# A change to a kernel

A Trainium2 kernel in raw Bass. Each change is traced through the code before it is run; then its result is given, and at the end why.

## The inputs

The reference program's inputs, by name, type and shape:

~~~text
x: float32 [3125, 256]
src: int32 [50000]
dst: int32 [50000]
edge_type_20: int32 [50000]
edge_type_8: int32 [50000]
edge_weight1: float32 [50000, 1]
node_type_4: int32 [3125]
L0_gnn_weight: float32 [20, 256, 256]
L1_gnn_W: float32 [256, 256]
L1_gnn_M: float32 [256, 256]
L2_gnn_k_linears: float32 [4, 256, 256]
L2_gnn_q_linears: float32 [4, 256, 256]
L2_gnn_v_linears: float32 [4, 256, 256]
L2_gnn_a_linears: float32 [4, 256, 256]
L2_gnn_relation_att: float32 [8, 4, 64, 64]
L2_gnn_relation_msg: float32 [8, 4, 64, 64]
L2_gnn_relation_pri: float32 [8, 4]
L2_gnn_skip: float32 [4]
L3_gnn_W: float32 [2, 256, 256]
L3_gnn_b: float32 [2, 256]
L3_gnn_resW: float32 [256, 256]
L3_gnn_resb: float32 [256]
~~~

## The kernel

This version passes the check below. Parts that the changes do not touch are left out, as marked.

~~~python
from contextlib import ExitStack
import concourse.bass as bass
from concourse import mybir
F32 = mybir.dt.float32
I32 = mybir.dt.int32
BF16 = mybir.dt.bfloat16
I16 = mybir.dt.int16
U16 = mybir.dt.uint16
ALU = mybir.AluOpType
ACT = mybir.ActivationFunctionType
AX = mybir.AxisListType
P = 128
NODES = 3125
EDGES = 50000
D = 256
# ... lines 16 to 22 left out
NT = -(-NODES // P)
# ... lines 24 to 31 left out
WINDOWS = NT + 1
# ... lines 33 to 49 left out
def sems(ctx, nc, stage, *names):
    return [ctx.enter_context(nc.semaphore(f"{stage}_{n}")) for n in names]
def bank(m, b, lo, hi):
    return m.ps[:, b, lo:hi]
def constants(nc, m):
    with ExitStack() as ctx:
        made, used = sems(ctx, nc, "const", "made", "used")
        m.spent = [made, used]
        block = ctx.enter_context(nc.Block())
        @block.gpsimd
        def _(pool):
            nc.gpsimd.iota(m.iota_i[:, :], [[1, P]], base=0, channel_multiplier=0).then_inc(made, 1)
            nc.gpsimd.iota(m.iota_p[:, :], [[1, 1]], base=0, channel_multiplier=1).then_inc(made, 1)
        @block.vector
        def _(dve):
            dve.wait_ge(made, 2)
            nc.vector.tensor_copy(m.cols[:, :], m.iota_i[:, :]).then_inc(used, 1)
            nc.vector.tensor_copy(m.rowid[:, :], m.iota_p[:, :]).then_inc(used, 1)
            nc.vector.memset(m.ones[:, :], 1.0).then_inc(used, 1)
            nc.vector.memset(m.eps[:, :], EPS).then_inc(used, 1)
            dve.wait_ge(used, 2)
            nc.vector.tensor_scalar(m.ident[:, :], m.cols[:, :], m.rowid[:, :], None, ALU.is_equal)
            nc.vector.tensor_scalar(m.lower[:, :], m.cols[:, :], m.rowid[:, :], None, ALU.is_gt)
class NodeSort:
    def __init__(self, ctx, nc, m, a):
# ... lines 75 to 84 left out
        (self.zeroed, self.types_in, self.counted, self.totals, self.grouped, self.spread) = sems(
            ctx, nc, "node", "zeroed", "types_in", "counted", "totals", "grouped", "spread")
        m.spent += [self.zeroed, self.types_in, self.counted, self.totals, self.grouped, self.spread]
# ... lines 88 to 139 left out
        first, after, held, base, skew, jump = (self.edge_f[:, k, :] for k in range(6))
# ... lines 141 to 172 left out
def sort_and_relation_table(nc, m, a):
    with ExitStack() as ctx:
# ... lines 175 to 201 left out
        (inputs, edges_in, x_in, x_zero, w_in, chain, counted, totals, weighed, placed, slots_ready,
         rec_zero, rec_ready, xs_ready, turned, xt_ready, product, emptied) = sems(
# ... lines 204 to 208 left out
        stored = sems(ctx, nc, "sort", "stored0", "stored1")
        m.spent += (inputs, edges_in, x_in, x_zero, w_in, chain, counted, totals, weighed, placed, slots_ready,
                      rec_zero, rec_ready, xs_ready, turned, xt_ready, product, emptied,
                      *stored)
        block = ctx.enter_context(nc.Block())
# ... lines 214 to 221 left out
        def _(sp):
            sp.dma_start(dst_i[:, :], a.dst).then_inc(edges_in, 16)
            sp.dma_start(src_i[:, :], a.src).then_inc(inputs, 16)
            sp.dma_start(r20_i[:, :], a.rel20).then_inc(inputs, 16)
            sp.dma_start(r8_i[:, :], a.rel8).then_inc(inputs, 16)
            sp.dma_start(weight[:, :], a.weight).then_inc(inputs, 16)
            nodes.sync(sp)
            sp.wait_ge(x_zero, 1)
            sp.dma_start(m.x[:, 0:NT - 1, :], a.x[0:(NT - 1) * P, :].rearrange("(t p) d -> p t d", p=P)).then_inc(x_in, 16)
            sp.dma_start(m.x[0:LAST, NT - 1, :], a.x[(NT - 1) * P:NODES, :]).then_inc(x_in, 16)
            for r in range(RELS20):
                sp.dma_start(w20[:, :, r * D:(r + 1) * D], a.w20[r].rearrange("(k p) d -> p k d", p=P)).then_inc(w_in, 16)
            def store(t, h):
                sp.dma_start(table[t * P:(t + 1) * P, h * half:(h + 1) * half], tb[:, h, :]).then_inc(stored[h], 16)
            for t in range(NT):
                for h in (0, 1):
                    sp.wait_ge(emptied, t * GROUPS20 + (h + 1) * HG)
                    store(t, h)
            sent = [sum(min(BURST, EJ - g * BURST) for g in range(b, -(-EJ // BURST), 2)) for b in (0, 1)]
            for h in (0, 1):
                sp.wait_ge(stored[h], 16 * NT)
                sp.wait_ge(scattered[h], 16 * sent[h])
        @block.gpsimd
        def _(pool):
            nc.gpsimd.memset(rec[:, :, :], 0.0).then_inc(rec_zero, 1)
            pool.wait_ge(rec_ready, 5)
            pool.wait_ge(slots_ready, 1)
            for j in range(EJ):
                b = j // BURST % 2
                if j % BURST == 0 and j >= 2 * BURST:
                    pool.wait_ge(scattered[b], 16 * bursts_before(j)[b])
                pool.indirect_dma_start(
                    out=m.records, out_offset=bass.IndirectOffsetOnAxis(ap=slots[:, j:j + 1], axis=0),
                    in_=rec[:, j, :], in_offset=None).then_inc(scattered[b], 16)
        @block.scalar
        def _(act):
# ... lines 258 to 267 left out
            def node_tile(t, first, last):
# ... lines 269 to 275 left out
                for g in range(GROUPS20):
                    if not first and g % HG == 0:
                        act.wait_ge(stored[g // HG], t * 16)
# ... lines 279 to 314 left out
        def _(dve):
# ... lines 316 to 362 left out
            W = WINDOWS
# ... lines 364 to 402 left out
def clear_spent(sp, m):
    for s in m.spent:
        sp.sem_clear(s)
    m.spent = []
def reload_records(nc, m):
    with ExitStack() as ctx:
        back, blank = sems(ctx, nc, "sorted", "records_back", "blank")
        block = ctx.enter_context(nc.Block())
        @block.sync
        def _(sp):
            clear_spent(sp, m)
            m.spent += [back, blank]
            sp.dma_start(m.rec[:, 0:USED, :], m.records.rearrange("(p t) f -> p t f", p=P)).then_inc(back, 16)
        @block.vector
        def _(dve):
            nc.vector.memset(m.rec[:, USED:TILES, :], 0.0).then_inc(blank, 1)
            dve.wait_ge(blank, 1)
            nc.vector.memset(m.rec[:, USED:TILES, F_DST], NO_DST).then_inc(blank, 1)
        @block.scalar
        def _(act):
            act.wait_ge(blank, 2)
            act.wait_ge(back, 16)
            for k, field in enumerate((F_ROW20, F_SRC)):
                nc.scalar.activation(m.rows_i[:, k, :], m.rec[:, :, field], ACT.Copy)
ROWS20, ROWS1, ROWS8 = range(3)
I_SLOT, I_NEED, I_WIN = range(3)
def edge_buffers(ctx, nc, m, stage):
    m.g = ctx.enter_context(nc.sbuf_tensor(f"{stage}_g", [P, 2 * RING, ACCW], F32))
    m.onehot = ctx.enter_context(nc.sbuf_tensor(f"{stage}_onehot", [P, 2 * UNROLL, P], F32))
    m.arrived, m.released = sems(ctx, nc, stage, "arrived", "released")
    m.spent += [m.arrived, m.released]
# ... lines 434 to 496 left out
class ItemColumns:
    PARTS = [(b, min(P, TILES - b * P)) for b in range(-(-TILES // P))]
    def __init__(self, ctx, nc, m):
# ... lines 500 to 502 left out
        self.turned, self.copied, self.placed, self.picks, self.found, self.lowered, self.ready = sems(
            ctx, nc, "columns", "turned", "copied", "placed", "picks", "found", "lowered", "ready")
        m.spent += [self.turned, self.copied, self.placed, self.picks, self.found, self.lowered, self.ready]
# ... lines 506 to 535 left out
    def vector(self, dve):
        m, nc = self.m, self.nc
        nc.vector.tensor_scalar(m.tile_key[:, :], m.rec[:, :, F_DST], float(P), m.rowid[:, :], ALU.mult, ALU.add)
        nc.vector.memset(m.dst_s[:, USED:TILES], NO_DST)
        dve.wait_ge(self.placed, 1)
        for b, n in self.PARTS:
            ins = nc.vector.tensor_scalar(m.pick[0:n, b, :], m.ps[0:n, 6, 0:2 * ITEMS], float(-b * P), m.rowid[0:n, :],
                                          ALU.add, ALU.is_equal)
        ins.then_inc(self.picks, 1)
        dve.wait_ge(self.found, 1)
        dve.wait_ge(self.lowered, 1)
        nc.vector.tensor_tensor(m.near[:, :], bank(m, 4, 0, 2 * ITEMS), m.low[:, :], ALU.subtract).then_inc(self.ready, 1)
        dve.wait_ge(self.ready, 2)
class TileSort:
    def __init__(self, ctx, nc, m, stage, first, count):
# ... lines 551 to 555 left out
        self.spread, self.ranked, self.permed, self.settled, self.kept = sems(
            ctx, nc, stage, "key_spread", "ranked", "permed", "settled", "settled_kept")
        m.spent += [self.spread, self.ranked, self.permed, self.settled, self.kept]
# ... lines 559 to 573 left out
    def vector(self, dve, i):
        m, nc = self.m, self.nc
        if i < self.count:
            t = self.first + i
            dve.wait_ge(self.spread, i + 1)
            if i >= 4:
                dve.wait_ge(self.permed, i - 3)
            if i >= 2:
                dve.wait_ge(self.ranked, i - 1)
            nc.vector.tensor_scalar(self.junk[:, i % 2, :], bank(m, self.SPREAD[i % 3], 0, P), m.tile_key[:, t:t + 1], 0.0,
                                    ALU.is_lt, ALU.add, accum_out=self.rank[:, i % 4:i % 4 + 1]).then_inc(self.ranked, 1)
        k = i - 1
        if 0 <= k < self.count:
            dve.wait_ge(self.ranked, k + 1)
            if k >= 4:
                dve.wait_ge(self.settled, k - 3)
            nc.vector.tensor_scalar(self.perm[:, k % 4, :], m.cols[:, :], self.rank[:, k % 4:k % 4 + 1], None,
                                    ALU.is_equal).then_inc(self.permed, 1)
# ... lines 592 to 598 left out
class SortedColumns:
    PART = 2 * ITEMS // 4
    TURN, FIND, MOVE, TURN_BACK, REPEAT = 180, 184, 187, 190, 190
    def __init__(self, ctx, nc, m, sorter):
# ... lines 603 to 606 left out
        self.turned, self.copied, self.found, self.moved, self.rows_turned, self.rows_copied, self.stored = sems(
            ctx, nc, "sorted_cols", "turned", "copied", "found", "moved", "rows_turned", "rows_copied", "stored")
        m.spent += [self.turned, self.copied, self.found, self.moved, self.rows_turned, self.rows_copied, self.stored]
# ... lines 610 to 628 left out
    def vector(self, dve, i):
        m, nc = self.m, self.nc
        if i == self.MOVE:
            dve.wait_ge(self.found, 1)
            nc.vector.tensor_tensor(m.near_s[:, :], bank(m, 5, 0, 2 * ITEMS), m.low[:, :], ALU.subtract).then_inc(self.moved, 1)
        if i == self.REPEAT:
            dve.wait_ge(self.moved, 1)
            nc.vector.tensor_copy(m.near_rep[:, :].rearrange("p (c h) -> p c h", h=HEADS),
                                  m.near_s[:, :].rearrange("p (c o) -> p c o", o=1).to_broadcast([P, 2 * ITEMS, HEADS]))
    def scalar(self, act):
# ... lines 639 to 650 left out
        for b in range(4):
            nc.scalar.dma_start(m.dst_rows[b * n * P:(b + 1) * n * P].rearrange("(t e) -> t e", e=P),
                                self.rows[0:n, b, :]).then_inc(self.stored, 16)
        act.wait_ge(self.stored, 64)
class SelfTerm:
    EVERY, AFTER, BANK = 6, 3, 3
    def __init__(self, ctx, nc, m, stage, weight, bias):
        self.nc, self.m, self.weight, self.bias = nc, m, weight, bias
        self.w = ctx.enter_context(nc.sbuf_tensor(f"{stage}_self_w", [P, 2, D], F32))
        self.weights_in, self.product, self.kept = sems(ctx, nc, stage, "self_weights_in", "self_product", "self_kept")
        m.spent += [self.weights_in, self.product, self.kept]
# ... lines 662 to 676 left out
    def vector(self, dve, i):
        t = self.tile(i - 1)
        if t is not None:
            m, nc = self.m, self.nc
            dve.wait_ge(self.product, t + 1)
            if self.bias is None:
                nc.vector.tensor_copy(m.q[:, t, :], bank(m, self.BANK, 0, D)).then_inc(self.kept, 1)
            else:
                nc.vector.tensor_tensor(m.q[:, t, :], self.bias, bank(m, self.BANK, 0, D), ALU.add).then_inc(self.kept, 1)
def aggregate_edges(nc, m, stage, table, rows, weighted=False, count=False, first=False, sorts=None, own=None, bias=None):
    BANKS = 3
    width = D + 1 if count else D
    with ExitStack() as ctx:
        edge_buffers(ctx, nc, m, stage)
        multiplied, onehot_ready, added, blank = sems(ctx, nc, stage, "multiplied", "onehot_ready", "added", "blank")
        m.spent += [multiplied, onehot_ready, added, blank]
        before = ItemColumns(ctx, nc, m) if first else None
# ... lines 694 to 696 left out
        block = ctx.enter_context(nc.Block())
        @block.gpsimd
        def _(pool):
            gather_all(pool, m, table, rows)
        @block.sync
        def _(sp):
            if self_term:
                self_term.load(sp)
            relay_pairs(sp, m, multiplied, UNROLL)
        @block.scalar
        def _(act):
            if before:
                before.scalar(act)
            if sorter:
                sorter.scalar(act)
            if columns:
                columns.scalar(act)
# ... lines 714 to 747 left out
        def _(dve):
            if before:
                before.vector(dve)
            if first:
                nc.vector.memset(m.acc[:, :, :], 0.0).then_inc(blank, 1)
# ... lines 753 to 770 left out
            def add(i):
                acc = window(m.acc, regs.win(i), 0, width)
                dve.wait_ge(multiplied, i + (UNROLL + 1))
                dve.wait_ge(added, i + UNROLL)
                nc.vector.tensor_tensor(acc, acc, bank(m, i % BANKS, 0, width), ALU.add).then_inc(added, 1)
# ... lines 776 to 788 left out
def attention_scores(nc, m):
# ... lines 790 to 792 left out
    with ExitStack() as ctx:
# ... lines 794 to 809 left out
        (spread_ready, q_spread, multiplied, scored, zeroed, near_turned, near_copied, stepped, gapped, score_turned,
         run_ready, top_ready, top_turned, topx_ready, apart_ready, onehot_ready, best_spread, absent_ready, best_ready,
         maxed) = sems(
# ... lines 813 to 815 left out
        loaded = sems(ctx, nc, "score", *(f"loaded{k}" for k in range(SPREADS // 2)))
        m.spent += [spread_ready, q_spread, multiplied, scored, zeroed, near_turned, near_copied, stepped, gapped,
                    score_turned, run_ready, top_ready, top_turned, topx_ready, apart_ready, onehot_ready, best_spread,
                    absent_ready, best_ready, maxed, *loaded]
        block = ctx.enter_context(nc.Block())
# ... lines 821 to 827 left out
        def _(sp):
            relay_pairs(sp, m, multiplied, UNROLL)
        @block.gpsimd
        def _(pool):
            gather_all(pool, m, m.table8k[0:ROWS * RELS8, :], ROWS8)
# ... lines 833 to 883 left out
        def _(act):
# ... lines 885 to 887 left out
            for i in range(total):
# ... lines 889 to 917 left out
                if 0 <= k < ITEMS:
                    s = k % UNROLL
                    act.wait_ge(apart_ready, k + 1)
                    nc.scalar.activation(m.onehot[:, 2 * s:2 * s + 2, :], apart[:, s, :, :], ACT.Relu, bias=m.ones[:, 0:1],
# ... lines 922 to 1014 left out
def attention_sum(nc, m):
    with ExitStack() as ctx:
# ... lines 1017 to 1023 left out
        (spread_ready, onehot_ready, max_spread, diff_ready, exp_ready, by_act, by_dve, multiplied, added) = sems(
            ctx, nc, "sum", "spread_ready", "onehot_ready", "max_spread", "diff_ready", "exp_ready",
            "by_act", "by_dve", "multiplied", "added")
        loaded = sems(ctx, nc, "sum", *(f"loaded{k}" for k in range(SPREADS // 2)))
        block = ctx.enter_context(nc.Block())
        ACT_HEADS = (2, 3)
        @block.sync
        def _(sp):
            relay_pairs(sp, m, multiplied, UNROLL)
        @block.gpsimd
        def _(pool):
            gather_all(pool, m, m.table8v[0:ROWS * RELS8, :], ROWS8)
# ... lines 1036 to 1085 left out
        def _(dve):
# ... lines 1087 to 1117 left out
            def add(i):
                acc = window(m.acc, regs.win(i))
                dve.wait_ge(multiplied, i + (UNROLL + 1))
                dve.wait_ge(added, i + UNROLL)
                nc.vector.tensor_tensor(acc, acc, bank(m, 4 + i % UNROLL, 0, ACCW), ALU.add).then_inc(added, 1)
# ... lines 1123 to 1133 left out
def layer_norm(nc, m, stage, prepare, out):
    with ExitStack() as ctx:
        chain, stats_ready, root_ready = sems(ctx, nc, stage, "norm_chain", "norm_stats", "norm_root")
        m.spent += [chain, stats_ready, root_ready]
        block = ctx.enter_context(nc.Block())
        @block.vector
        def _(dve):
            steps = [0]
            def step(ins):
                steps[0] += 1
                ins.then_inc(chain, 1)
                dve.wait_ge(chain, steps[0])
            prepare(step)
            for t in range(NT):
                step_or_none = nc.vector.bn_stats(m.stats[:, t, :], m.acc[:, t, 0:D])
            step(step_or_none)
            for t in range(NT):
                last = nc.vector.bn_aggr(m.mv[:, t, :], m.stats[:, t, :])
            last.then_inc(stats_ready, 1)
            dve.wait_ge(root_ready, 1)
            step(nc.vector.reciprocal(m.rstd[:, :], m.std[:, :]))
            for t in range(NT):
                nc.vector.tensor_scalar(out[:, t, 0:D], m.acc[:, t, 0:D], m.mv[:, t, 0:1], m.rstd[:, t:t + 1],
                                        ALU.subtract, ALU.mult)
        @block.scalar
        def _(act):
            act.wait_ge(stats_ready, 1)
            nc.scalar.activation(m.std[:, :], m.mv[:, :, 1], ACT.Sqrt, bias=m.eps[:, :], scale=1.0).then_inc(root_ready, 1)
class TileNorm:
    def __init__(self, ctx, nc, m, stage):
        self.nc, self.m = nc, m
        self.summed, self.stats_ready, self.merged, self.rooted, self.inverted, self.normed = sems(
            ctx, nc, stage, "norm_summed", "norm_stats", "norm_merged", "norm_rooted", "norm_inverted", "normed")
        m.spent += [self.summed, self.stats_ready, self.merged, self.rooted, self.inverted, self.normed]
    def gather_stats(self, dve, t):
        if 0 <= t < NT:
            dve.wait_ge(self.summed, t + 1)
            self.nc.vector.bn_stats(self.m.stats[:, t, :], self.m.acc[:, t, 0:D]).then_inc(self.stats_ready, 1)
# ... lines 1172 to 1175 left out
    def root(self, act, t):
        if 0 <= t < NT:
            act.wait_ge(self.merged, t + 1)
            self.nc.scalar.activation(self.m.std[:, t:t + 1], self.m.mv[:, t, 1:2], ACT.Sqrt, bias=self.m.eps[:, :],
                                      scale=1.0).then_inc(self.rooted, 1)
# ... lines 1181 to 1184 left out
    def norm(self, dve, t, out):
        if 0 <= t < NT:
            dve.wait_ge(self.inverted, t + 1)
            self.nc.vector.tensor_scalar(out[:, t, 0:D], self.m.acc[:, t, 0:D], self.m.mv[:, t, 0:1],
                                         self.m.rstd[:, t:t + 1], ALU.subtract, ALU.mult).then_inc(self.normed, 1)
    def vector(self, dve, i, out):
        self.norm(dve, i - 5, out)
        self.invert(dve, i - 4)
        self.merge(dve, i - 2)
        self.gather_stats(dve, i - 1)
class Projection:
    SLOTS = 4
    def __init__(self, ctx, nc, m, stage, weight, table, scale, turns, products):
# ... lines 1198 to 1202 left out
        self.weights_in, self.turned, self.xt_ready, self.product, self.tb_ready = sems(
            ctx, nc, stage, "weights_in", "turned", "xt_ready", "product", "tb_ready")
        self.stored = sems(ctx, nc, stage, *(f"stored{k}" for k in range(self.SLOTS)))
        m.spent += [self.weights_in, self.turned, self.xt_ready, self.product, self.tb_ready, *self.stored]
    def load(self, sp):
        sp.dma_start(self.w[:, :, :], self.weight.rearrange("(k p) d -> p k d", p=P)).then_inc(self.weights_in, 16)
    def store(self, sp, t):
        sp.wait_ge(self.tb_ready, t + 1)
        sp.dma_start(self.table[t * P:(t + 1) * P, :], self.tb[:, t % self.SLOTS, :]).then_inc(self.stored[t % self.SLOTS], 16)
    def stored_all(self, sp):
        for k in range(self.SLOTS):
            sp.wait_ge(self.stored[k], 16 * len(range(k, NT, self.SLOTS)))
# ... lines 1215 to 1218 left out
                pe.wait_ge(self.xt_ready, t - len(self.turns) + 1)
            for k in (0, 1):
                mm = pe.transpose(bank(self.m, self.turns[t % len(self.turns)], k * P, (k + 1) * P),
                                  src[:, t, k * P:(k + 1) * P], self.m.ident[:, :])
            mm.then_inc(self.turned, 1)
    def keep_turned(self, act, t):
        if 0 <= t < NT:
            act.wait_ge(self.turned, t + 1)
            self.nc.scalar.activation(self.m.xt[:, t, :, :], bank(self.m, self.turns[t % len(self.turns)], 0, D)
                                      .rearrange("p (k n) -> p k n", k=2), ACT.Copy).then_inc(self.xt_ready, 1)
    def multiply(self, pe, t):
        if 0 <= t < NT:
            if t == 0:
                pe.wait_ge(self.weights_in, 16)
            pe.wait_ge(self.xt_ready, t + 1)
            if t >= len(self.products):
                pe.wait_ge(self.tb_ready, t - len(self.products) + 1)
            for k in (0, 1):
                mm = pe.matmul(bank(self.m, self.products[t % len(self.products)], 0, D), self.m.xt[:, t, k, :],
                               self.w[:, k, :], start=(k == 0), stop=(k == 1))
            mm.then_inc(self.product, 1)
    def to_rows(self, act, t, kept=None):
        if 0 <= t < NT:
            if t >= self.SLOTS:
                act.wait_ge(self.stored[t % self.SLOTS], 16 * (t // self.SLOTS))
                if kept is not None:
                    act.wait_ge(kept, t - self.SLOTS + 1)
            act.wait_ge(self.product, t + 1)
            rows = bank(self.m, self.products[t % len(self.products)], 0, D)
            if self.scale is None:
                ins = self.nc.scalar.activation(self.tb[:, t % self.SLOTS, :], rows, ACT.Copy)
            else:
                ins = self.nc.scalar.activation(self.tb[:, t % self.SLOTS, :], rows, ACT.Copy, scale=self.scale[:, t:t + 1])
            ins.then_inc(self.tb_ready, 1)
def first_layer_nodes(nc, m, a):
    with ExitStack() as ctx:
        norm = TileNorm(ctx, nc, m, "rel")
        rows = Projection(ctx, nc, m, "conv", a.m1, m.table1, None, (0, 1, 2), (3, 4, 5))
        marks_back, = sems(ctx, nc, "marks", "marks_back")
        m.spent += [marks_back]
        block = ctx.enter_context(nc.Block())
# ... lines 1260 to 1265 stand in the diff
        @block.sync
        def _(sp):
            rows.load(sp)
            for t in range(NT):
                rows.store(sp, t)
            sp.wait_ge(m.marked, 16 * NT)
            with nc.allow_non_contiguous_dma(reason="two numbers per node"):
                sp.dma_start(m.marks[:, :, :], m.sorted_marks.rearrange("(t p) f -> p t f", p=P)).then_inc(marks_back, 16)
            rows.stored_all(sp)
            sp.wait_ge(marks_back, 16)
        @block.tensor
        def _(pe):
            for i in range(NT + 1):
                rows.turn(pe, i, m.x, norm.normed)
                rows.multiply(pe, i - 1)
        @block.scalar
        def _(act):
            for i in range(NT + 9):
                norm.root(act, i - 3)
                rows.keep_turned(act, i - 6)
# ... lines 1286 to 1296 stand in the diff
                                                   ALU.add).then_inc(norm.summed, 1)
            nc.vector.memset(m.acc[:, NT, :], 0.0)
def hidden_nodes(nc, m, a, h):
    with ExitStack() as ctx:
        rows = Projection(ctx, nc, m, "gcn1", a.w3[1], m.table1, m.dis, (0, 1, 2), (3, 4, 5))
        summed, cut, kept = sems(ctx, nc, "gcn1", "summed", "cut", "kept")
        m.spent += [summed, cut, kept]
        block = ctx.enter_context(nc.Block())
        @block.sync
        def _(sp):
            rows.load(sp)
            for t in range(NT):
                rows.store(sp, t)
            rows.stored_all(sp)
        @block.tensor
        def _(pe):
            for i in range(NT + 1):
                rows.turn(pe, i, h, cut)
                rows.multiply(pe, i - 1)
        @block.scalar
        def _(act):
            for i in range(NT + 2):
                rows.keep_turned(act, i)
                rows.to_rows(act, i - 2, kept)
        @block.vector
        def _(dve):
            for i in range(NT + 4):
                if i < NT:
                    nc.vector.scalar_tensor_tensor(h[:, i, :], m.acc[:, i, 0:D], m.dis[:, i:i + 1], m.q[:, i, :], ALU.mult,
                                                   ALU.add).then_inc(summed, 1)
                if 1 <= i <= NT:
                    dve.wait_ge(summed, i)
                    nc.vector.tensor_scalar(h[:, i - 1, :], h[:, i - 1, :], 0.0, None, ALU.max).then_inc(cut, 1)
                t = i - 4
                if 0 <= t < NT:
                    dve.wait_ge(rows.tb_ready, t + 1)
                    nc.vector.tensor_copy(m.acc[:, t, 0:D], rows.tb[:, t % rows.SLOTS, :]).then_inc(kept, 1)
# ... lines 1334 to 1341 stand in the diff
            for t in range(NT):
                n = min(P, NODES - t * P)
                sp.wait_ge(norm.normed, t + 1)
                sp.dma_start(out[t * P:t * P + n, :], h[0:n, t, :]).then_inc(stored, 16)
            sp.wait_ge(stored, 16 * NT)
# ... lines 1347 to 1361 stand in the diff
def attention_tables(nc, m, a):
    with ExitStack() as ctx:
        def sb(name, shape, dt=F32):
            return ctx.enter_context(nc.sbuf_tensor(name, shape, dt))
        w = sb("w_kvq", [P, 2, NTYPES, 3 * D])
        xs = sb("xs5", [P, NT, D])
        xc = sb("xc5", [P, 2, D])
        xt = sb("xt5", [P, 2, 2, P])
        kv = sb("kv5", [P, 2, 2 * D])
        kvt = sb("kvt5", [P, 2, 4, P])
        qs = sb("qs5", [P, 2, D])
        rel = sb("rel", [P, 2, 2, RELS8 * DK])
        att = sb("att", [DK, 2, RELS8, P])
        pri = sb("pri", [P, RELS8 * HEADS])
        tb = sb("tb5", [P, 2, RELS8, D])
        flat = sb("flat5", [NT, 2, P])
        into = sb("into5", [P, 4, GROUPS])
        into_i = sb("into_i", [P, GROUPS], I32)
        norm = TileNorm(ctx, nc, m, "conv")
        (weights_in, rel_in, chain, dis_summed, dis_rooted, joined, back0, back1, back2, back3, back4, marks_turned,
         marks_flat, marks_found, into_ready, rel_ready, picked, turned, xt_ready, typed, kv_ready, q_ready, kv_turned, kvt_ready,
         product, even, odd, att_turned, q_stored) = sems(
            ctx, nc, "att", "weights_in", "rel_in", "chain", "dis_summed", "dis_rooted", "joined", "back0", "back1",
            "back2", "back3", "back4", "marks_turned", "marks_flat", "marks_found", "into_ready", "rel_ready", "picked", "turned",
            "xt_ready", "typed", "kv_ready", "q_ready", "kv_turned", "kvt_ready", "product", "even", "odd", "att_turned",
            "q_stored")
        placed, stored, q_slots = m.placed, m.stored, m.q_slots
        back = [back0, back1, back2, back3, back4]
        m.spent += [weights_in, rel_in, chain, dis_summed, dis_rooted, joined, *back, marks_turned, marks_flat,
                    marks_found, into_ready, rel_ready, picked, turned, xt_ready, typed, kv_ready, q_ready, kv_turned, kvt_ready,
                    product, even, odd, att_turned, q_stored]
        block = ctx.enter_context(nc.Block())
        tables = [m.table8k.rearrange("(n r) d -> n (r d)", r=RELS8), m.table8v.rearrange("(n r) d -> n (r d)", r=RELS8)]
        PART = NT // 5
        G = GROUPS
        @block.sync
        def _(sp):
            for j, src in enumerate((a.k_lin, a.v_lin, a.q_lin)):
                for ty in range(NTYPES):
                    sp.dma_start(w[:, :, ty, j * D:(j + 1) * D], src[ty].rearrange("(k p) d -> p k d", p=P)).then_inc(weights_in, 16)
            for h in range(HEADS):
                o = (h % 2) * DK
                sp.dma_start(att[:, h // 2, :, o:o + DK], a.rel_att[:, h, :, :].rearrange("r d e -> d r e")).then_inc(rel_in, 16)
                sp.dma_start(rel[o:o + DK, 1, h // 2, :].rearrange("p (r e) -> p r e", r=RELS8),
                             a.rel_msg[:, h, :, :].rearrange("r d e -> d r e")).then_inc(rel_in, 16)
            sp.dma_start(pri[:, :], a.pri.rearrange("(o r) h -> o (r h)", o=1).to_broadcast([P, RELS8 * HEADS])).then_inc(rel_in, 16)
            for k, v in enumerate((a.b[0], a.b[1], a.resb)):
                sp.dma_start(m.bias[:, k, :], v.rearrange("(o n) -> o n", o=1).to_broadcast([P, D])).then_inc(m.bias_in, 16)
            sp.wait_ge(placed, 16 * NT)
            for part in range(5):
                sp.dma_start(xs[:, part * PART:(part + 1) * PART, :], m.sorted_x[part * PART * P:(part + 1) * PART * P, :]
                             .rearrange("(t p) d -> p t d", p=P)).then_inc(back[part], 16)
            for b in (0, 1):
                sp.wait_ge(q_slots[b], 16 * (G // 2))
            sp.dma_start(m.q[:, 0:NT, :], m.q_rows[0:ROWS, :].rearrange("(t p) d -> p t d", p=P)).then_inc(q_stored, 16)
            sp.wait_ge(q_stored, 16)
            for j in (0, 1):
                sp.wait_ge(stored[j], 16 * G)
            sp.wait_ge(m.bias_in, 48)
        @block.gpsimd
# ... lines 1422 to 1427 stand in the diff
            pool.wait_ge(into_ready, 1)
            for i in range(G):
                where = bass.IndirectOffsetOnAxis(ap=into_i[:, i:i + 1], axis=0)
                pool.wait_ge(q_ready, i + 1)
                pool.indirect_dma_start(out=m.q_rows, out_offset=where, in_=qs[:, i % 2, :],
                                        in_offset=None).then_inc(q_slots[i % 2], 16)
                for j in (0, 1):
                    pool.wait_ge(even, 4 * i + 2 * j + 2)
                    pool.wait_ge(odd, 4 * i + 2 * j + 2)
                    pool.indirect_dma_start(out=tables[j], out_offset=where,
                                            in_=tb[:, j, :, :].rearrange("p r d -> p (r d)"),
                                            in_offset=None).then_inc(stored[j], 16)
        @block.tensor
        def _(pe):
            for f in (0, 1):
                mm = pe.transpose(m.ps[0:NT, 0, f * P:(f + 1) * P], m.marks[:, :, f], m.ident[:, :])
            mm.then_inc(marks_turned, 1)
            pe.wait_ge(rel_in, 16 * 9)
            for hh in (0, 1):
                for r in range(RELS8):
                    mm = pe.transpose(bank(m, 4 + hh, r * DK, (r + 1) * DK), att[:, hh, r, :], m.ident[0:DK, 0:DK])
            mm.then_inc(att_turned, 1)
            pe.wait_ge(marks_flat, 1)
            for f in (0, 1):
                mm = pe.matmul(bank(m, 1, f * G, (f + 1) * G), flat[:, f, :], m.group_pick[0:NT, :], start=True, stop=True)
            mm.then_inc(marks_found, 1)
            regs = [pe.alloc_register(f"group_kind{k}") for k in range(3)]
            def load(i):
                pe.load([regs[i % 3]], m.groups[0:1, i, 1:2])
            def turn(i):
                pe.wait_ge(picked, i + 1)
                if i >= 1:
                    pe.wait_ge(xt_ready, i)
                for k in (0, 1):
                    mm = pe.transpose(bank(m, 0, k * P, (k + 1) * P), xc[:, i % 2, k * P:(k + 1) * P], m.ident[:, :])
                mm.then_inc(turned, 1)
            def by_type(i):
                kind = pe.snap(regs[i % 3], min_val=0, max_val=NTYPES - 1)
                pe.wait_ge(xt_ready, i + 1)
                if i >= 1:
                    pe.wait_ge(kv_ready, i)
                    pe.wait_ge(q_ready, i)
# ... lines 1470 to 1510 left out
        def to_table(eng, copy, i, half, done):
            for g in range(half, 8, 2):
                j, h = g // HEADS, g % HEADS
                if i >= 1:
                    eng.wait_ge(stored[j], i * 16)
# ... lines 1516 to 1518 left out
        def _(act):
# ... lines 1520 to 1522 left out
            act.wait_ge(marks_turned, 1)
            copy(flat[:, :, :], m.ps[0:NT, 0, 0:2 * P].rearrange("p (f n) -> p f n", f=2)).then_inc(marks_flat, 1)
            for t in range(NT):
                norm.root(act, t)
            regs = [act.alloc_register(f"group_tile{k}") for k in range(3)]
            def load(i):
                if i < G:
                    act.load([regs[i % 3]], m.groups[0:1, i, 0:1])
            def pick(i):
                if i < G:
                    if i >= 2:
                        act.wait_ge(turned, i - 1)
                    copy(xc[:, i % 2, :], window(xs, act.snap(regs[i % 3], min_val=0, max_val=NT - 1))).then_inc(picked, 1)
            for i in range(3):
                load(i)
            for b in range(5):
                act.wait_ge(back[b], 16)
            pick(0)
            pick(1)
            for i in range(G):
                pick(i + 2)
                load(i + 3)
                act.wait_ge(typed, i + 1)
                if i >= 2:
                    act.wait_ge(kv_turned, i - 1)
                copy(kv[:, i % 2, :], bank(m, 1, 0, 512)).then_inc(kv_ready, 1)
                act.wait_ge(kv_turned, i + 1)
                if i >= 2:
                    act.wait_ge(product, 8 * (i - 1))
                copy(kvt[:, i % 2, :, :], bank(m, 3, 0, 512).rearrange("p (c n) -> p c n", c=4)).then_inc(kvt_ready, 1)
                to_table(act, copy, i, 1, odd)
            for r in regs:
                act.free_register(r)
        @block.vector
        def _(dve):
            steps = [0]
            def step(ins):
                steps[0] += 1
                ins.then_inc(chain, 1)
                dve.wait_ge(chain, steps[0])
            nc.vector.tensor_scalar(m.dis[:, :], m.acc[:, 0:NT, D], 1.0, None, ALU.add).then_inc(dis_summed, 1)
# ... lines 1564 to 1573 stand in the diff
                                                   ALU.add).then_inc(norm.summed, 1)
# ... lines 1575 to 1581 stand in the diff
            nc.vector.reciprocal(m.dis[:, :], m.dis[:, :])
            dve.wait_ge(marks_found, 1)
            found = bank(m, 1, 0, 2 * G)
            step(nc.vector.tensor_scalar(into[:, 3, :], m.cols[:, 0:G], float(P), m.rowid[:, :], ALU.mult, ALU.add))
            step(nc.vector.scalar_tensor_tensor(into[:, 0, :], found[:, 0:G], -float(ROWS), into[:, 3, :], ALU.add, ALU.subtract))
            step(nc.vector.tensor_tensor(into[:, 1, :], found[:, G:2 * G], m.group_kind[:, :], ALU.is_equal))
            step(nc.vector.tensor_tensor(into[:, 2, :], into[:, 0, :], into[:, 1, :], ALU.mult))
            nc.vector.scalar_tensor_tensor(into_i[:, :], into[:, 2, :], float(ROWS), into[:, 3, :], ALU.add,
                                           ALU.add).then_inc(into_ready, 1)
            dve.wait_ge(rel_in, 16 * 9)
            step(nc.vector.tensor_scalar(pri[:, :], pri[:, :], 1.0 / SQRT_DK, None, ALU.mult))
            dve.wait_ge(att_turned, 1)
            for h in range(HEADS):
                o = (h % 2) * DK
                view = lambda v: v.rearrange("p (r e) -> p r e", r=RELS8)
                by = pri[o:o + DK, :].rearrange("p (r h) -> p r h", h=HEADS)[:, :, h:h + 1].to_broadcast([DK, RELS8, DK])
                ins = nc.vector.tensor_tensor(view(rel[o:o + DK, 0, h // 2, :]), by,
                                              view(m.ps[o:o + DK, 4 + h // 2, 0:512]), ALU.mult)
            ins.then_inc(rel_ready, 1)
            def columns(i):
                dve.wait_ge(turned, i + 1)
                if i >= 2:
                    dve.wait_ge(typed, i - 1)
                nc.vector.tensor_copy(xt[:, i % 2, :, :], bank(m, 0, 0, D).rearrange("p (k n) -> p k n", k=2)).then_inc(xt_ready, 1)
            columns(0)
            columns(1)
            for i in range(G):
                dve.wait_ge(typed, i + 1)
                if i >= 2:
                    dve.wait_ge(q_slots[i % 2], 16 * (i // 2))
                nc.vector.tensor_copy(qs[:, i % 2, :], bank(m, 2, 0, D)).then_inc(q_ready, 1)
                if i + 2 < G:
                    columns(i + 2)
                to_table(dve, nc.vector.tensor_copy, i, 0, even)
def attention_output(nc, m, a):
    with ExitStack() as ctx:
        def sb(name, shape, dt=F32):
            return ctx.enter_context(nc.sbuf_tensor(name, shape, dt))
        w = sb("w_a", [P, 2, NTYPES * D])
        xt = sb("xt8", [P, 2, 2, P])
        rden = sb("rden", [P, NT, HEADS])
# ... lines 1623 to 1627 left out
        weights_in, small_in, types_zero, chain, exp_ready, divided, turned, xt_ready, product, emptied, own, kept = sems(
            ctx, nc, "out", "weights_in", "small_in", "types_zero", "chain", "exp_ready", "divided", "turned", "xt_ready",
            "product", "emptied", "own", "kept")
        m.spent += [weights_in, small_in, types_zero, chain, exp_ready, divided, turned, xt_ready, product, emptied, own, kept]
        norm = TileNorm(ctx, nc, m, "att")
        rows = Projection(ctx, nc, m, "gcn0", a.w3[0], m.table1, m.dis, (6,), (7,))
        block = ctx.enter_context(nc.Block())
        @block.sync
        def _(sp):
            sp.dma_start(skip[:, :], a.skip.rearrange("(o n) -> o n", o=1).to_broadcast([P, NTYPES])).then_inc(small_in, 16)
            sp.wait_ge(types_zero, 1)
            with nc.allow_non_contiguous_dma(reason="a node per partition"):
                sp.dma_start(types_i[:, 0:NT - 1], a.node_type[0:(NT - 1) * P].rearrange("(t p) -> p t", p=P)).then_inc(small_in, 16)
                sp.dma_start(types_i[0:LAST, NT - 1:NT], a.node_type[(NT - 1) * P:NODES].rearrange("(p o) -> p o", o=1)).then_inc(small_in, 16)
            for ty in range(NTYPES):
                sp.dma_start(w[:, :, ty * D:(ty + 1) * D], a.a_lin[ty].rearrange("(k p) d -> p k d", p=P)).then_inc(weights_in, 16)
            rows.load(sp)
            for t in range(NT):
                rows.store(sp, t)
            rows.stored_all(sp)
        @block.tensor
        def _(pe):
            pe.wait_ge(weights_in, 16 * NTYPES)
            def turn(t):
# ... lines 1652 to 1654 left out
                for k in (0, 1):
                    mm = pe.transpose(bank(m, t % 2, k * P, (k + 1) * P), m.acc[:, t, k * P:(k + 1) * P], m.ident[:, :])
# ... lines 1657 to 1667 left out
            for i in range(NT + 4):
# ... lines 1669 to 1673 left out
                rows.turn(pe, i - 3, m.x, norm.normed)
        @block.scalar
        def _(act):
            act.wait_ge(small_in, 48)
            nc.scalar.activation(gate[:, :], skip[:, :], ACT.Exp, scale=-1.0).then_inc(exp_ready, 1)
            for i in range(NT + 6):
                if i < NT:
                    act.wait_ge(turned, i + 1)
                    if i >= 2:
                        act.wait_ge(product, i - 1)
                    nc.scalar.activation(xt[:, i % 2, :, :], bank(m, i % 2, 0, D).rearrange("p (k n) -> p k n", k=2),
                                         ACT.Copy).then_inc(xt_ready, 1)
                norm.root(act, i - 2)
                rows.keep_turned(act, i - 4)
                rows.to_rows(act, i - 5, kept)
        @block.vector
        def _(dve):
# ... lines 1691 to 1696 left out
            step(nc.vector.tensor_scalar(rden[:, :, :], m.acc[:, 0:NT, D:ACCW], 1e-30, None, ALU.max))
            step(nc.vector.reciprocal(rden[:, :, :], rden[:, :, :]))
            def divide(t):
                v = m.acc[:, t, 0:D].rearrange("p (h d) -> p h d", d=DK)
                nc.vector.tensor_tensor(v, v, rden[:, t, :].rearrange("p (h o) -> p h o", o=1).to_broadcast([P, HEADS, DK]),
                                        ALU.mult).then_inc(divided, 1)
            def combine(t):
                dve.wait_ge(product, t + 1)
                for ty in range(NTYPES):
                    prev = m.x[:, t, :] if ty == 0 else tmp[:, t % 2, ty - 1, :]
                    into = m.acc[:, t, 0:D] if ty == NTYPES - 1 else tmp[:, t % 2, ty, :]
# ... lines 1708 to 1714 left out
                ins.then_inc(norm.summed, 1)
                dve.wait_ge(norm.summed, t + 1)
# ... lines 1717 to 1725 left out
            for i in range(NT + 6):
                if i + 4 < NT:
                    divide(i + 4)
                if i < NT:
                    combine(i)
                    norm.gather_stats(dve, i)
                    norm.merge(dve, i)
                norm.invert(dve, i - 1)
                norm.norm(dve, i - 1, m.x)
                t = i - 5
                if 0 <= t < NT:
                    dve.wait_ge(rows.tb_ready, t + 1)
                    nc.vector.tensor_copy(m.acc[:, t, 0:D], rows.tb[:, t % rows.SLOTS, :]).then_inc(kept, 1)
def vector_block(nc, m, stage, body):
    with ExitStack() as ctx:
        chain, = sems(ctx, nc, stage, "chain")
        m.spent.append(chain)
        block = ctx.enter_context(nc.Block())
        @block.vector
        def _(dve):
            steps = [0]
            def step(ins):
                steps[0] += 1
                ins.then_inc(chain, 1)
                dve.wait_ge(chain, steps[0])
            body(step)
def four_graph_layers(nc, a, out):
    with ExitStack() as ctx:
# ... lines 1754 to 1787 left out
        m.sp_tick, = sems(ctx, nc, "own", "sp_tick")
        m.scattered = sems(ctx, nc, "all", "scattered0", "scattered1")
        m.marked, m.placed = sems(ctx, nc, "all", "marked", "placed")
        m.stored = sems(ctx, nc, "all", "stored_k", "stored_v")
        m.q_slots = sems(ctx, nc, "all", "q_slot0", "q_slot1")
        constants(nc, m)
        with ExitStack() as c2:
            made, = sems(c2, nc, "ids", "made")
            m.spent.append(made)
# ... lines 1797 to 1799 left out
            def _(pool):
                nc.gpsimd.iota(ids_i[:, :], [[1, ITEMS]], base=0, channel_multiplier=0).then_inc(made, 1)
            @block.vector
            def _(dve):
                dve.wait_ge(made, 1)
                nc.vector.tensor_copy(m.cols16[:, :], m.iota_i[:, :])
                nc.vector.tensor_copy(m.item_ids[:, :], ids_i[:, :])
# ... lines 1807 to 1809 left out
        m.acc = sb("acc", [P, WINDOWS, ACCW])
# ... lines 1811 to 1815 left out
        m.q = sb("q", [P, WINDOWS, D])
        m.mx = sb("mx", [P, WINDOWS, HEADS])
        m.bias = sb("bias", [P, 3, D])
        m.gathered = sems(ctx, nc, "all", *(f"gathered{k}" for k in range(RING)))
        m.gather_stages = 0
        m.mx_written, m.bias_in = sems(ctx, nc, "all", "mx_written", "bias_in")
# ... lines 1822 to 1825 left out
        feat = m.acc[:, 0:NT, 0:D]
# ... lines 1827 to 1843 left out
            def _(sp):
                clear_spent(sp, m)
# ... lines 1846 to 1851 left out
            def _(sp):
                clear_spent(sp, m)
# ... lines 1854 to 1865 left out
            def _(sp):
                clear_spent(sp, m)
# ... lines 1868 to 1896 left out
~~~

## The check

Each version is built for the chip and then run in the instruction-level simulator with its race detector on. The run must end, and the outputs must be finite and agree with the reference within bounds. A version can fail by a data race, a semaphore race, a deadlock, NaN or inf, wrong values, a read of memory that it has not written, or a refusal by the build. The simulator fills memory that was never written with NaN and refuses most reads of bytes that still belong to an earlier tile.

## Change 1, to the kernel above

~~~diff
--- before.py
+++ after.py
@@ -1260,6 +1260,8 @@
         @block.gpsimd
         def _(pool):
             for t in range(NT):
+                pool.wait_ge(norm.normed, t + 1)
+                nc.gpsimd.memset(m.acc[:, t, :], 0.0)
                 pool.indirect_dma_start(
                     out=m.sorted_marks, out_offset=bass.IndirectOffsetOnAxis(ap=m.node_pos[:, t:t + 1], axis=0),
                     in_=m.node_mark[:, t, :], in_offset=None).then_inc(m.marked, 16)
@@ -1286,11 +1288,7 @@
                 rows.to_rows(act, i - 8)
         @block.vector
         def _(dve):
-            for i in range(NT + 6):
-                t = i - 6
-                if 0 <= t < NT:
-                    dve.wait_ge(norm.normed, t + 1)
-                    nc.vector.memset(m.acc[:, t, :], 0.0)
+            for i in range(NT + 5):
                 norm.vector(dve, i, m.x)
                 if i < NT:
                     nc.vector.scalar_tensor_tensor(m.acc[:, i, 0:D], m.acc[:, i, 0:D], 0.0, m.x[:, i, :], ALU.max,
@@ -1334,8 +1332,8 @@
 def last_nodes(nc, m, h, out):
     with ExitStack() as ctx:
         norm = TileNorm(ctx, nc, m, "gcn")
-        joined, stored = sems(ctx, nc, "end", "joined", "stored")
-        m.spent += [joined, stored]
+        joined, cut, stored = sems(ctx, nc, "end", "joined", "cut", "stored")
+        m.spent += [joined, cut, stored]
         block = ctx.enter_context(nc.Block())
         @block.sync
         def _(sp):
@@ -1347,15 +1345,20 @@
         @block.scalar
         def _(act):
             for t in range(NT):
+                act.wait_ge(joined, t + 1)
+                nc.scalar.activation(h[:, t, :], m.acc[:, t, 0:D], ACT.Relu).then_inc(cut, 1)
+                norm.root(act, t - 4)
+            for t in range(NT - 4, NT):
                 norm.root(act, t)
+        @block.gpsimd
+        def _(pool):
+            for t in range(NT):
+                pool.wait_ge(cut, t + 1)
+                nc.gpsimd.tensor_tensor(m.acc[:, t, 0:D], h[:, t, :], m.x[:, t, :], ALU.add).then_inc(norm.summed, 1)
         @block.vector
         def _(dve):
-            for i in range(NT + 7):
-                norm.vector(dve, i - 1, h)
-                if 1 <= i <= NT:
-                    dve.wait_ge(joined, i)
-                    nc.vector.scalar_tensor_tensor(m.acc[:, i - 1, 0:D], m.acc[:, i - 1, 0:D], 0.0, m.x[:, i - 1, :], ALU.max,
-                                                   ALU.add).then_inc(norm.summed, 1)
+            for i in range(NT + 9):
+                norm.vector(dve, i - 3, h)
                 if i < NT:
                     nc.vector.scalar_tensor_tensor(m.acc[:, i, 0:D], m.acc[:, i, 0:D], m.dis[:, i:i + 1], m.q[:, i, :],
                                                    ALU.mult, ALU.add).then_inc(joined, 1)
@@ -1422,6 +1425,7 @@
         def _(pool):
             for t in range(NT):
                 pool.wait_ge(norm.normed, t + 1)
+                nc.gpsimd.memset(m.acc[:, t, :], 0.0)
                 pool.indirect_dma_start(
                     out=m.sorted_x, out_offset=bass.IndirectOffsetOnAxis(ap=m.node_pos[:, t:t + 1], axis=0),
                     in_=m.x[:, t, :], in_offset=None).then_inc(placed, 16)
@@ -1564,10 +1568,6 @@
             dve.wait_ge(dis_summed, 1)
             for i in range(NT + 7):
                 norm.vector(dve, i - 1, m.x)
-                t = i - 8
-                if 0 <= t < NT:
-                    dve.wait_ge(norm.normed, t + 1)
-                    nc.vector.memset(m.acc[:, t, :], 0.0)
                 if 1 <= i <= NT:
                     dve.wait_ge(joined, i)
                     nc.vector.scalar_tensor_tensor(m.acc[:, i - 1, 0:D], m.acc[:, i - 1, 0:D], 0.0, m.x[:, i - 1, :], ALU.max,
@@ -1575,7 +1575,7 @@
                 if i < NT:
                     nc.vector.tensor_tensor(m.acc[:, i, 0:D], m.acc[:, i, 0:D], m.q[:, i, :], ALU.add).then_inc(joined, 1)
             dve.wait_ge(norm.normed, NT)
-            for t in range(NT - 1, WINDOWS):
+            for t in range(NT, WINDOWS):
                 nc.vector.memset(m.acc[:, t, :], 0.0)
             nc.vector.memset(m.q[:, NT, :], 0.0)
             dve.wait_ge(dis_rooted, 1)
~~~

### Trace

1. The hunks in order.
 - Hunk 1: in `first_layer_nodes`, the Pool loop gains `pool.wait_ge(norm.normed, t + 1)` and a memset of `m.acc[:, t, :]`, ahead of the indirect store of `node_mark`.
 - Hunk 2: the DVE memset of `m.acc[:, t, :]` and its wait go; the loop is `NT + 5` instead of `NT + 6`.
 - Hunk 3: `last_nodes` gains the semaphore `cut`.
 - Hunk 4: ACT computes Relu from `m.acc` into `h`, Pool adds `m.x` into `m.acc` and raises `norm.summed`; `norm.root` is delayed by 4, `norm.vector` is called with `i - 3`, the loop is `NT + 9`.
 - Hunk 5: in `attention_tables`, Pool gains the memset of `m.acc[:, t, :]`.
 - Hunks 6 and 7: the DVE memset at `i - 8` goes and the tail memset starts at `NT` instead of `NT - 1`.
 Here NT = 25 and WINDOWS = 26. No buffer and no PSUM bank is added.

2. Hunks 1 and 2, coverage. `norm.vector(dve, i, m.x)` calls `self.norm(dve, i - 5, out)`. Tile 24 is normed at i = 29, and `range(30)` ends at 29, so all 25 increments of `normed` occur. Pool clears tiles 0 to 24 and DVE still clears tile 25 with `nc.vector.memset(m.acc[:, NT, :], 0.0)`. All 26 windows are covered once.

3. Can the Pool memset hit a tile that DVE still uses? For tile 7: the sum writes acc[7] and raises `summed`; `gather_stats` waits `summed >= 8`, reads acc[7] and raises `stats_ready`; merge, root and invert follow; `norm` waits `inverted >= 8`, reads acc[7] and raises `normed` to 8. Pool waits for 8. The increment sits on the last reader, and a waited chain puts the earlier readers before it, save that the waits inside `merge` and `invert` are in left-out lines. DVE is also a strict FIFO. Columns D and up of the tile have no visible reader in this block. This closes on `pool.wait_ge(norm.normed, t + 1)`.

4. Does the removed DVE wait on `normed` protect anything else? After it, DVE wrote only acc tiles t and NT and did norm work on later tiles. `m.std`, `m.mv` and `m.rstd` are indexed by t, and `m.x[:, t, :]` is written once by the norm, after the sum read it. PE has its own wait, as `norm.normed` is passed to `rows.turn`. Nothing relied on it.

5. Does the later Pool DMA close a cycle? SP waits `m.marked >= 16 * NT` after its stores, and the stores wait on `tb_ready`. That comes from ACT and PE, which wait on `normed` and on SP's own earlier stores. None waits on Pool. Pool waits only on DVE, and DVE waits on ACT's roots. ACT at step i runs root(i - 3) before keep_turned(i - 6) and to_rows(i - 8), so it asks for older tiles only. No cycle.

6. Does the Pool memset finish before the next stage adds into acc? It carries no increment. The DMA behind it is no proof of completion. The stage ends with the exit of its `nc.Block()`, the same boundary that follows the semaphore-less DVE memset of acc[25]. The Block's exit code is not printed, and that it waits for Pool as for DVE is the assumption left standing here.

7. Hunk 5. Is column D still needed when Pool wipes the whole row? `m.dis` is formed from `m.acc[:, 0:NT, D]` with `.then_inc(dis_summed, 1)`, and DVE does `dve.wait_ge(dis_summed, 1)` before its loop. Every `normed` increment comes later, so the read is over by the first memset. Tile t itself: `joined` is waited on before the relu sum, and then the chain of step 3 holds.

8. Hunks 6 and 7, counts. `norm.vector(dve, i - 1, ...)` norms tile i - 6; tile 24 at i = 30, and `range(32)` reaches 31. The old memset at i - 8 covered 0 to 23, and the old tail covered 24 and 25. Now Pool covers 0 to 24 and the tail 25, so no two engines write one tile. The indirect DMA reads `m.x[:, t, :]`, which the memset does not touch.

9. Hunk 4, data chain for tile 10. DVE writes acc[10] = acc*dis + q and `joined` reaches 11. ACT waits `joined >= 11`, writes h[10], `cut` reaches 11. Pool waits `cut >= 11`, writes acc[10] = h[10] + x[10], `summed` reaches 11. DVE's `gather_stats(10)` waits for 11. Norm then overwrites h[10] only after `inverted`, which descends from `summed`, so Pool's read of h[10] is done. SP's store waits on `normed`. The result max(acc, 0) + x is the old one.

10. What if `h` aliases another buffer? The call is left out. If it is `feat = m.acc[:, 0:NT, 0:D]`, each write is in place on one tile, in the chain of step 9, and correct. If it were `m.x`, the Relu would destroy the residual that Pool adds. Other stages name `m.x` directly as norm output while these two take `h` beside `m.x`, and `hidden_nodes` writes `h` while `last_nodes` still adds `m.x`. That points away from an alias with `m.x` but does not prove it.

11. Deadlock in `last_nodes`. DVE trip i does norm(i-8), invert(i-7), merge(i-5), gather(i-4), then joined i.
 - Trips 0 to 3 only join tiles 0 to 3.
 - Trip 4: gather(0) needs `summed` 1, from Pool and from ACT t = 0, which needs `joined` 1. Met.
 - ACT t = 4 needs `joined` 5 (trip 4), then root(0) needs `merged` 1 (trip 5).
 - Trip 7: invert(0) needs `rooted` 1 from ACT t = 4. Gather(3) needs `cut` 4 from ACT t = 3. Both met.
 - Trip 15: invert(8) needs ACT t = 12, which needs `joined` 13 (trip 12) and `merged` 9 (trip 13). Met.
 - End: in-loop roots reach tile 20; the tail `range(NT - 4, NT)` covers 21 to 24. Norm(24) is at i = 32, and `range(34)` reaches 33, an empty trip. SP sees `normed` 25.
 No wait points forward.

12. Legality. Pool `tensor_tensor` reads h and x and writes acc, all SBUF fp32 of [128, 256]; the ban on Pool touching PSUM is not engaged. Pool's memsets are on SBUF. Relu without a bias has the form of the kernel's `ACT.Exp, scale=-1.0`. The Trainium skill places relu in every table set, so Relu and Sqrt together need no switch of table set. Pool's add reads only partitions of its own core, so the warning about consecutive Pool instructions does not bite; its input `h` comes from ACT through `cut`.

13. Semaphores. `summed` now has one producer, Pool, and `cut` has one, ACT. `end_cut` differs from `gcn1_cut`. `cut` is added to `m.spent`. One extra semaphore shifts which ids are handed out late in the kernel; the allocator and the clears at that point are left out, so nothing is concluded from it.

14. Weighing. No fault follows from the printed lines. The riskiest new access is Pool's memset of the live accumulator, closed by `pool.wait_ge(norm.normed, t + 1)` together with the wait on `dis_summed`. The next is Pool's sum, closed by `cut` and `summed`. What remains is the identity of `h`, the block boundary and the semaphore allocation. The forecast is a pass.

Verdict before the run: it passes the check (chance of passing: 85 in 100).

### Result

The version passed the check. It also gave the right result on a Trainium2 chip.

## Why change 1 passed

A near version failed with a data race:

~~~text
RaceCondition: Single-core race (core 0)
WRITE(acc) without proper synchronization with prior op WRITE(acc) which is DVE instruction #2759, but this WRITE is only synchronized with DVE instructions through #2758.
Prior Instruction I-33318 : DVE Memset wait:S[conv_normed]>=25 out=[dt.float32@acc_set+6240:[[6760, 128], [1, 260]]] mode=Const constant=0 
Current Instruction I-30050 :  PL Memset wait:S[conv_normed]>=25 out=[dt.float32@acc_set+6240:[[6760, 128], [1, 260]]] mode=Const constant=0 
~~~

From that version to this one:

~~~diff
--- before.py
+++ after.py
@@ -1576,5 +1576,5 @@
                     nc.vector.tensor_tensor(m.acc[:, i, 0:D], m.acc[:, i, 0:D], m.q[:, i, :], ALU.add).then_inc(joined, 1)
             dve.wait_ge(norm.normed, NT)
-            for t in range(NT - 1, WINDOWS):
+            for t in range(NT, WINDOWS):
                 nc.vector.memset(m.acc[:, t, :], 0.0)
             nc.vector.memset(m.q[:, NT, :], 0.0)
~~~

The easiest place to break was the clearing of `m.acc` in `attention_tables`, which the change splits between two engines. Pool clears tiles 0 to 24 after `pool.wait_ge(norm.normed, t + 1)`. DVE keeps a tail, and `for t in range(NT, WINDOWS):` limits it to tile 25.

The near version started that tail at `NT - 1`, tile 24. Its message shows both memsets at `acc_set+6240`, and 6240 = 24 × 260, so they hit the same tile. Both wait for `conv_normed` >= 25. Pool is synchronized only through DVE #2758 and the DVE memset is #2759, so the shared wait orders each after the norms but neither after the other. In the original kernel DVE issued every one of these clears, in its own queue.

The deciding rule comes from the message: two engines' writes to the same bytes need a synchronization between them, even when both store 0. On a chip that overlap was not run; since both store zeros, harm is unlikely.

Each Pool clear is itself safe. The increment of `normed` sits on the norm that reads the tile last, and `dve.wait_ge(dis_summed, 1)` precedes the loop, so column D has been read. In `last_nodes`, `joined`, `cut` and `summed` pass each tile from DVE to ACT to Pool and back.

The trace in hindsight. The forecast was right. Step 8 decided it: old clears covered 0 to 23 plus a tail of 24 and 25, new ones cover 0 to 24 plus 25, "so no two engines write one tile"; the near version fails exactly there. Steps 3, 7, 9 and 11 close the other hazards, and the trace's counts hold: last norms at i = 29, 30 and 32, in-loop roots up to tile 20. One sentence of step 4 is false as written: after the removed wait DVE did not write only acc tiles t and NT, since the same trip also wrote `m.acc[:, i, 0:D]`, six tiles ahead of t. That write does not depend on `normed` for tile t, so the step's conclusion stands. Step 3 left `merge` and `invert` to omitted lines; step 6 assumed the Block exit, step 10 the identity of `h`, and step 13 the semaphore allocator. The pass shows that none of these doubts breaks this version in the simulator, and the chip run gave the right result, without showing how each is ordered.

To carry over. When part of a clearing loop moves to another engine, list the tiles each engine now writes, including the tail loop's first index; two engines waiting for the same semaphore value are not ordered with each other.
